# A change to a kernel

A Trainium2 kernel in raw Bass. Each change is traced through the code before it is run; then its result is given, and at the end why.

## The inputs

From the reference program:

~~~python
kernel_name = 'mk_conv_seq_d2_conv_nchw512_6e242d'
~~~

The reference program's inputs, by name, type and shape:

~~~text
x: float32 [2, 512, 48, 48]
L0_conv_gn_w: float32 [512]
L0_conv_gn_b: float32 [512]
L0_conv_qkv_w: float32 [1536, 512]
L0_conv_qkv_b: float32 [1536]
L0_conv_proj_w: float32 [512, 512]
L0_conv_proj_b: float32 [512]
L1_conv_Wq: float32 [576, 512]
L1_conv_Wk: float32 [576, 512]
L1_conv_Wv: float32 [512, 512]
L1_conv_Wout: float32 [512, 512]
L1_conv_bout: float32 [512]
~~~

## The kernel

This version passes the check below. Parts that the changes do not touch are left out, as marked.

~~~python
from contextlib import ExitStack
import concourse.bass as bass
from concourse import mybir
F32 = mybir.dt.float32
ALU = mybir.AluOpType
ACT = mybir.ActivationFunctionType
AX = mybir.AxisListType
P = 128
SIDE = 48
B, C, HW = 2, 512, SIDE * SIDE
T = B * HW
CT = C // P
D = 64
PAIRS = C // (2 * D)
GROUP = C // 32
CH = 384
NCH = T // CH
TT = CH // P
KT = HW // P
JB = HW // CH
KC = KT // 3
NB = B * PAIRS * JB
SCALE = float(D) ** -0.5
GN_EPS = 1e-5
NORM_STEPS = 10
SHIFT_DVE = 208
SHIFT_LAG, EXP_LAG, PV_LAG, PAIR_LAG, DEN_LAG = 7, 9, 10, 10, 11
TURN_AT, BROADCAST_AT = 0, 1
PV_COPY_AT, DEN_COPY_AT, DEN_TURN_AT, DEN_SPREAD_AT, STORE_AT = 3, 5, 2, 3, 3
def is_block(t, *numbers):
    return isinstance(t, int) and t in numbers
def sb_(ctx, nc, name, shape, dt=F32):
    return ctx.enter_context(nc.sbuf_tensor(name, shape, dt))
def norm_buffers(ctx, nc, psum, x_sb, par, gmat):
    N = B * CT
    gn = {"x": x_sb, "par": par, "gmat": gmat, "mean": psum[:, 6, 0:N], "pvar": psum[:, 7, 0:N],
          "stats": sb_(ctx, nc, "gn_stats", [P, N, JB, 6]), "mv": sb_(ctx, nc, "gn_mv", [P, N, 2])}
    for name in ("dif", "var", "sd", "rstd", "tmp", "scale", "shift"):
        gn[name] = sb_(ctx, nc, f"gn_{name}", [P, N])
    for name in ("parts_done", "tiles_done", "mean_mm", "dev_done", "var_mm", "var_done", "root_done", "step"):
        gn[name + "_sem"] = ctx.enter_context(nc.semaphore(name))
    gn["x_in"] = [ctx.enter_context(nc.semaphore(f"x_in{n}")) for n in range(N)]
    return gn
def norm_part(nc, dve, gn, n, j):
    b, c = divmod(n, CT)
    if j == 0:
        dve.wait_ge(gn["x_in"][n], 16)
    nc.vector.bn_stats(gn["stats"][:, n, j, :], gn["x"][:, c, b * HW + j * CH:b * HW + (j + 1) * CH])\
        .then_inc(gn["parts_done_sem"], 1)
def norm_tiles(nc, dve, gn, b):
    dve.wait_ge(gn["parts_done_sem"], CT * JB * (b + 1))
    for n in range(b * CT, (b + 1) * CT):
        nc.vector.bn_aggr(gn["mv"][:, n, :], gn["stats"][:, n, :, :]).then_inc(gn["tiles_done_sem"], 1)
def norm_mean(nc, pe, gn, b):
    s = slice(b * CT, (b + 1) * CT)
    pe.wait_ge(gn["tiles_done_sem"], CT * (b + 1))
    nc.tensor.matmul(gn["mean"][:, s], gn["gmat"], gn["mv"][:, s, 0], start=True, stop=True)\
        .then_inc(gn["mean_mm_sem"], 1)
def norm_variance(nc, pe, gn, b):
    s = slice(b * CT, (b + 1) * CT)
    pe.wait_ge(gn["dev_done_sem"], b + 1)
    nc.tensor.matmul(gn["pvar"][:, s], gn["gmat"], gn["var"][:, s], start=True, stop=True)\
        .then_inc(gn["var_mm_sem"], 1)
def norm_root(nc, act, gn, b):
    s = slice(b * CT, (b + 1) * CT)
    act.wait_ge(gn["var_done_sem"], b + 1)
    nc.scalar.activation(gn["sd"][:, s], gn["var"][:, s], ACT.Sqrt).then_inc(gn["root_done_sem"], 1)
def norm_scale(nc, dve, gn, b):
    s = slice(b * CT, (b + 1) * CT)
    dif, var, sd, rs, tmp = [gn[k][:, s] for k in ("dif", "var", "sd", "rstd", "tmp")]
    mean, pvar, scale, shift = [gn[k][:, s] for k in ("mean", "pvar", "scale", "shift")]
    step = gn["step_sem"]
    done = [b * NORM_STEPS]
    def in_turn(ins):
        done[0] += 1
        ins.then_inc(step, 1)
        dve.wait_ge(step, done[0])
    dve.wait_ge(gn["tiles_done_sem"], CT * (b + 1))
    dve.wait_ge(gn["mean_mm_sem"], b + 1)
    in_turn(nc.vector.tensor_tensor(dif, gn["mv"][:, s, 0], mean, ALU.subtract))
    in_turn(nc.vector.tensor_tensor(tmp, dif, dif, ALU.mult))
    nc.vector.tensor_tensor(var, tmp, gn["mv"][:, s, 1], ALU.add).then_inc(gn["dev_done_sem"], 1)
    dve.wait_ge(gn["var_mm_sem"], b + 1)
    nc.vector.tensor_scalar(var, pvar, GN_EPS, None, ALU.add).then_inc(gn["var_done_sem"], 1)
    dve.wait_ge(gn["root_done_sem"], b + 1)
    dve.wait_ge(gn["var_done_sem"], b + 1)
    in_turn(nc.vector.reciprocal(rs, sd))
    in_turn(nc.vector.tensor_tensor(tmp, rs, rs, ALU.mult))
    in_turn(nc.vector.tensor_tensor(tmp, tmp, var, ALU.mult))
    in_turn(nc.vector.tensor_scalar(tmp, tmp, -0.5, 1.5, ALU.mult, ALU.add))
    in_turn(nc.vector.tensor_tensor(rs, rs, tmp, ALU.mult))
    in_turn(nc.vector.tensor_tensor(scale, rs, gn["par"]["gn_w"], ALU.mult))
    in_turn(nc.vector.tensor_tensor(tmp, scale, mean, ALU.mult))
    in_turn(nc.vector.tensor_tensor(shift, gn["par"]["gn_b"], tmp, ALU.subtract))
    assert done[0] == (b + 1) * NORM_STEPS
def first_norm_stage(nc, gn, x_d, small, weights, w_in):
    with ExitStack() as ctx:
        small_in = ctx.enter_context(nc.semaphore("small_in"))
        block = ctx.enter_context(nc.Block())
        @block.sync
        def _(sp):
            def load_x(n):
                b, c = divmod(n, CT)
                sp.dma_start(gn["x"][:, c, b * HW:(b + 1) * HW],
                             x_d[c * P:(c + 1) * P, b * HW:(b + 1) * HW]).then_inc(gn["x_in"][n], 16)
            for n in range(CT):
                load_x(n)
                if n == 0:
                    for dst, src in small:
                        sp.dma_start(dst, src).then_inc(small_in, 16)
            for n, (dst, src) in enumerate(weights):
                sp.dma_start(dst, src).then_inc(w_in[n], 16)
            for n in range(CT, B * CT):
                load_x(n)
        @block.tensor
        def _(pe):
            pe.wait_ge(small_in, 16 * len(small))
            norm_mean(nc, pe, gn, 0)
            norm_variance(nc, pe, gn, 0)
        @block.scalar
        def _(act):
            norm_root(nc, act, gn, 0)
        @block.vector
        def _(dve):
            for n in range(CT):
                for j in range(JB):
                    norm_part(nc, dve, gn, n, j)
            norm_tiles(nc, dve, gn, 0)
            norm_scale(nc, dve, gn, 0)
def out_projection(nc, bank, w, att):
    for c in range(CT):
        mm = nc.tensor.matmul(bank, w[c], att[:, c, :], start=(c == 0), stop=(c == CT - 1))
    return mm
def qkv_stage(nc, name, psum, bufs, weights, w_in, qkv, norm=None, out_proj=None):
    with ExitStack() as ctx:
        def sem(n):
            return ctx.enter_context(nc.semaphore(f"{name}_{n}"))
# ... lines 138 to 154 left out
        MT = 2 * CT
        def qk_bank(m):
            return psum[:, m % 4, 0:CH]
        def v_bank(p, tt):
            return psum[:, 4 + (TT * p + tt) % 2, 0:C]
        def out_bank(m):
            return psum[:, 6 + m % 2, 0:CH]
        def tokens(i):
            return bass.ds(i * CH, CH)
        def pairs_of_chunks(engine, pair):
            pair(0, False)
            with engine.Fori(1, NCH // 2 - 1) as it:
                pair(it, False)
            pair(NCH // 2 - 1, True)
        def add_embedding(engine, m):
            rows = bufs["emb_parts"][:, m, 0:SIDE].unsqueeze(2).broadcast_to([P, SIDE, SIDE])
            cols = bufs["emb_parts"][:, m, SIDE:2 * SIDE].unsqueeze(1).broadcast_to([P, SIDE, SIDE])
            return engine.tensor_tensor(bufs["emb_table"][:, m, :].rearrange("p (h w) -> p h w", h=SIDE),
                                        rows, cols, ALU.add)
        @block.sync
        def _(sp):
            def load_att(i, p):
                sp.dma_start(att[p][:, :, :], out_proj["att"].rearrange("(c p) t -> p c t", p=P)[:, :, tokens(i)])\
                    .then_inc(att_in[p], 16)
            def load_res(i, p):
                sp.dma_start(res[p][:, :, :], out_proj["res"].rearrange("(c p) t -> p c t", p=P)[:, :, tokens(i)])\
                    .then_inc(res_in[p], 16)
            for dst, src, signal in weights:
                sp.dma_start(dst, src).then_inc(signal, 16)
            if out_proj:
                load_att(1, 1)
                load_res(1, 1)
            def pair(it, last):
                for p in range(2):
                    i = 2 * it + p
                    if out_proj:
                        if not last:
                            sp.wait_ge(out_mm, CT * (i + 1))
                            load_att(i + 2, p)
                        sp.wait_ge(xc_ready, CT * (i + 1))
                        if not last:
                            load_res(i + 2, p)
                        sp.dma_start(out_proj["dst"].rearrange("(c p) t -> p c t", p=P)[:, :, tokens(i)],
                                     xc[p][:, :, :]).then_inc(x_stored[p], 16)
                    for half, stored in ((0, q_stored), (1, k_stored)):
                        sp.wait_ge(qk_out, MT * i + CT * (half + 1))
                        sp.dma_start(qkv["qk"].rearrange("m p t -> p m t")[:, half * CT:(half + 1) * CT, tokens(i)],
                                     qk[half][:, :, :]).then_inc(stored, 16)
                    sp.wait_ge(v_done, TT * (i + 1))
                    sp.dma_start(qkv["v"][tokens(i), :].rearrange("(a p) d -> p a d", p=P),
                                 vo[p][:, :, :]).then_inc(v_stored[p], 16)
            pairs_of_chunks(sp, pair)
            for p in range(2):
                if out_proj:
                    sp.wait_ge(x_stored[p], 16 * (NCH // 2))
                sp.wait_ge(v_stored[p], 16 * (NCH // 2))
            sp.wait_ge(q_stored, 16 * NCH)
            sp.wait_ge(k_stored, 16 * NCH)
        @block.tensor
        def _(pe):
            def out_tiles(i, p):
                pe.wait_ge(att_in[p], 16 * (i // 2 + 1))
                for m in range(CT):
                    if m >= 2:
                        pe.wait_ge(xc_ready, CT * i + m - 1)
                    elif m == 0 and not is_block(i, 0):
                        pe.wait_ge(xc_ready, CT * i)
                    w = [out_proj["w"][:, c, m * P:(m + 1) * P] for c in range(CT)]
                    out_projection(nc, out_bank(m), w, att[p]).then_inc(out_mm, 1)
            if emb:
                pe.wait_ge(w_in[emb["w_at"]], 16)
                pe.wait_ge(w_in[emb["x_at"]], 16)
                for m in range(MT):
                    mm = nc.tensor.matmul(psum[:, 4 + m // 4, (m % 4) * P:(m % 4) * P + 2 * SIDE],
                                          emb["w"][:, m * P:(m + 1) * P], emb["x"][:, :], start=True, stop=True)
                mm.then_inc(emb_mm, 1)
            if out_proj:
                pe.wait_ge(w_in[out_proj["w_at"]], 16)
                out_tiles(0, 0)
            pe.wait_ge(w_in[qkv["w_at"]], 16)
            def pair(it, last):
                for p in range(2):
                    i = 2 * it + p
                    pe.wait_ge(xc_ready, CT * (i + 1))
                    for m in range(MT):
                        if m >= 4:
                            pe.wait_ge(qk_out, MT * i + m - 3)
                        elif m == 0 and not is_block(i, 0):
                            pe.wait_ge(qk_out, MT * i)
                        for c in range(CT):
                            mm = nc.tensor.matmul(qk_bank(m), qkv["w"][:, c, m * P:(m + 1) * P], xc[p][:, c, :],
                                                  start=(c == 0), stop=(c == CT - 1))
                        mm.then_inc(qk_mm, 1)
                    if norm and is_block(i, 1):
                        norm_mean(nc, pe, norm, 1)
                    if out_proj and not (last and p == 1):
                        out_tiles(i + 1, 1 - p)
                    if is_block(i, 0):
                        pe.wait_ge(w_in[qkv["wv_at"]], 16)
                        if emb:
                            pe.wait_ge(emb_copied, 1)
                    for tt in range(TT):
                        if tt >= 2:
                            pe.wait_ge(v_done, TT * i + tt - 1)
                        elif tt == 0 and not is_block(i, 0):
                            pe.wait_ge(v_done, TT * i)
                        for c in range(CT):
                            mm = nc.tensor.matmul(v_bank(p, tt), xc[p][:, c, tt * P:(tt + 1) * P], qkv["wv"][:, c, :],
                                                  start=(c == 0), stop=(c == CT - 1))
                        mm.then_inc(v_mm, 1)
                        if norm and is_block(i, 1) and tt == 0:
                            norm_variance(nc, pe, norm, 1)
            pairs_of_chunks(pe, pair)
        @block.scalar
        def _(act):
            if emb:
                act.wait_ge(emb_mm, 1)
                nc.scalar.activation(bufs["emb_parts"][:, :, :].rearrange("p (a m) t -> p a m t", a=2),
                                     psum[:, 4:6, :].rearrange("p a (m t) -> p a m t", m=4)[:, :, :, 0:2 * SIDE],
                                     ACT.Copy).then_inc(emb_copied, 1)
            def pair(it, last):
                for p in range(2):
                    i = 2 * it + p
                    for m in range(MT):
                        half, mt = divmod(m, CT)
                        if mt == 0 and not is_block(i, 0):
                            act.wait_ge((q_stored, k_stored)[half], 16 * i)
                        act.wait_ge(qk_mm, MT * i + m + 1)
                        nc.scalar.activation(qk[half][:, mt, :], qk_bank(m), ACT.Identity, bias=bias[:, m:m + 1])\
                            .then_inc(qk_out, 1)
                    if norm and is_block(i, 1):
                        norm_root(nc, act, norm, 1)
            if not emb:
                pairs_of_chunks(act, pair)
        @block.gpsimd
        def _(pool):
            if emb:
                pool.wait_ge(emb_copied, 1)
                for m in range(1, MT, 2):
                    add_embedding(nc.gpsimd, m).then_inc(emb_pool, 1)
        @block.vector
        def _(dve):
# ... lines 297 to 322 left out
            def pair(it, last):
                for p in range(2):
# ... lines 325 to 344 left out
                    for tt in range(TT):
                        if tt == 0 and not is_block(i, 0, 1):
                            dve.wait_ge(v_stored[p], 16 * it)
                        dve.wait_ge(v_mm, TT * i + tt + 1)
                        if bv is not None and is_block(i, 0):
                            dve.wait_ge(w_in[qkv["bv_at"]], 16)
                        if bv is not None:
                            d = nc.vector.tensor_tensor(vo[p][:, tt, :], v_bank(p, tt), bv[:, :], ALU.add)
                        else:
                            d = nc.vector.tensor_copy(vo[p][:, tt, :], v_bank(p, tt))
                        d.then_inc(v_done, 1)
            def emb_of(i, m):
                return bufs["emb_table"][:, m, bass.ds(i % JB * CH, CH)]
            pairs_of_chunks(dve, pair)
def output_stage(nc, name, psum, bufs, early, bias, att_d, res_d, out_d):
    with ExitStack() as ctx:
        def sem(n):
            return ctx.enter_context(nc.semaphore(f"{name}_{n}"))
# ... lines 363 to 365 left out
        res_in = [early["res_in"], sem("res_in1")]
        out_mm, summed = sem("out_mm"), sem("summed")
        stored = [sem(f"stored{p}") for p in range(2)]
        block = ctx.enter_context(nc.Block())
        def rows(d, i):
            return d.rearrange("(c p) t -> p c t", p=P)[:, :, bass.ds(i * CH, CH)]
        def bank(p, m):
            return psum[:, CT * p + m, 0:CH]
        @block.sync
        def _(sp):
            sp.dma_start(att[1][:, :, :], rows(att_d, 1)).then_inc(att_in[1], 16)
            sp.dma_start(res[1][:, :, :], rows(res_d, 1)).then_inc(res_in[1], 16)
            with sp.Fori(0, NCH // 2 - 1) as it:
                for p in range(2):
                    i = 2 * it + p
                    sp.wait_ge(out_mm, CT * (i + 1))
                    sp.dma_start(att[p][:, :, :], rows(att_d, i + 2)).then_inc(att_in[p], 16)
                    sp.wait_ge(summed, CT * (i + 1))
                    sp.dma_start(res[p][:, :, :], rows(res_d, i + 2)).then_inc(res_in[p], 16)
        @block.scalar
        def _(act):
            with act.Fori(0, NCH // 2) as it:
                for p in range(2):
                    act.wait_ge(summed, CT * (2 * it + p + 1))
                    act.dma_start(rows(out_d, 2 * it + p), xc[p][:, :, :]).then_inc(stored[p], 16)
            for p in range(2):
                act.wait_ge(stored[p], 16 * (NCH // 2))
        @block.tensor
        def _(pe):
            pe.wait_ge(w_in, 16)
            def pair(it):
                for p in range(2):
                    i = 2 * it + p
                    pe.wait_ge(att_in[p], 16 * (it + 1))
                    if not is_block(i, 0, 1):
                        pe.wait_ge(summed, CT * (i - 1))
                    for m in range(CT):
                        out_projection(nc, bank(p, m), [w[:, c, m * P:(m + 1) * P] for c in range(CT)], att[p])\
                            .then_inc(out_mm, 1)
            pair(0)
            with pe.Fori(1, NCH // 2) as it:
                pair(it)
        @block.vector
        def _(dve):
            def pair(it):
                for p in range(2):
                    i = 2 * it + p
                    dve.wait_ge(res_in[p], 16 * (it + 1))
                    if not is_block(i, 0, 1):
                        dve.wait_ge(stored[p], 16 * it)
                    for m in range(CT):
                        dve.wait_ge(out_mm, CT * i + m + 1)
                        nc.vector.scalar_tensor_tensor(out=xc[p][:, m, :], in0=bank(p, m), scalar=bias[:, m:m + 1],
                                                       in1=res[p][:, m, :], op0=ALU.add, op1=ALU.add)\
                            .then_inc(summed, 1)
            pair(0)
            with dve.Fori(1, NCH // 2) as it:
                pair(it)
def attention_stage(nc, name, psum, bufs, qk_d, v_d, att_d, next_loads):
    with ExitStack() as ctx:
        def sem(n):
            return ctx.enter_context(nc.semaphore(f"{name}_{n}"))
        kst, qst, vst, prob = bufs["kst"], bufs["qst"], bufs["vst"], bufs["prob"]
        run, fold, mx, mcol = bufs["run"], bufs["fold"], bufs["mx"], bufs["mcol"]
        den, dsum, dcol, dwide = bufs["den"], bufs["dsum"], bufs["dcol"], bufs["dwide"]
        pvr, ob, two_tiles = bufs["pvr"], bufs["ob"], bufs["two_tiles"]
        ones, ident = bufs["ones"], bufs["ident"]
        q_in = [sem(f"q_in{p}") for p in range(2)]
        k_in = [sem(f"k_in{c}") for c in range(KC)]
        v_in = [sem(f"v_in{c}") for c in range(KC)]
        scored = sem("scored")
        copied = sem("copied")
        maxed = sem("maxed")
        folded = sem("folded")
        turned = sem("turned")
        reduced = sem("reduced")
        broadcast = sem("broadcast")
        mx_ready = sem("mx_ready")
        dve_shifted, pool_shifted = sem("dve_shifted"), sem("pool_shifted")
        exp_done = sem("exp_done")
        paired = sem("paired")
        pv_done = sem("pv_done")
        den_copied, pv_copied = sem("den_copied"), sem("pv_copied")
        den_turned, den_summed, inverted = sem("den_turned"), sem("den_summed"), sem("inverted")
        widened, spread = sem("widened"), sem("spread")
        normed = sem("normed")
        stored = [sem(f"stored{p}") for p in range(2)]
        block = ctx.enter_context(nc.Block())
        def slot(t, s):
            return KT * t + s + 1
        def scored_count(g):
            return 2 * KT + g
        def pv_count(t, c):
            return 2 * KC + KC * t + c + 1
        def maxed_count(t, s):
            return (KT - 2) * t + s - 1
        def group(t, c):
            return KC * t + c + 1
        def before(t, n):
            return isinstance(t, int) and t < n
        def live(t):
            return not isinstance(t, int) or 0 <= t < NB
        def last(t):
            return isinstance(t, int) and t == NB - 1
        def s_banks(k):
            return psum[:, 2 * k:2 * k + 2, :]
        pv_bank = psum[:, 6, 0:CH]
        den_bank = psum[:, 7, 0:CH]
        def behind(t, par, c, lag):
            d = (lag - c + KC - 1) // KC
            return t - d, (par + d) % 2, c - lag + d * KC
        def shift_part(engine, par, c, q0, q1):
            x = prob[par][:, :, 3 * c:3 * c + 3, q0:q1]
            m = mx[par][:, :, q0:q1].unsqueeze(2).broadcast_to([P, 2, 3, q1 - q0])
            return engine.tensor_tensor(x, x, m, ALU.subtract)
        def blocks(engine, body):
            for t in range(4):
                body(t, t % 2)
            with engine.Fori(0, (NB - 4) // 2) as it:
                for p in range(2):
                    body(2 * it + 4 + p, p)
            for t in range(NB, NB + 3):
                body(t, t % 2)
        @block.sync
        def _(sp):
            with sp.Fori(0, B) as b, sp.Fori(0, PAIRS) as hp:
                pair = b * PAIRS + hp
                for j in range(JB):
                    t = pair * JB + j
                    sp.wait_ge(scored, scored_count(slot(t - 2, KT - 1)))
                    sp.dma_start(
                        qst[j % 2][:, :],
                        qk_d[bass.ds(hp, 1), :, bass.ds(b * HW + j * CH, CH)].rearrange("m p t -> p (m t)"))\
                        .then_inc(q_in[j % 2], 16)
                    if j == 0:
                        for c in range(KC):
                            sp.wait_ge(scored, scored_count(slot(t - 1, 3 * c + 2)))
                            sp.dma_start(
                                kst[:, c * CH:(c + 1) * CH],
                                qk_d[bass.ds(PAIRS + hp, 1), :, bass.ds(b * HW + c * CH, CH)]
                                .rearrange("m p t -> p (m t)")).then_inc(k_in[c], 16)
                    if j == 1:
                        for c in range(KC):
                            sp.wait_ge(pv_done, pv_count(t - 2, c))
                            sp.dma_start(
                                vst[:, 3 * c:3 * c + 3, :],
                                v_d[bass.ds(b * HW + c * CH, CH), bass.ds(hp * P, P)]
                                .rearrange("(a p) d -> p a d", p=P)).then_inc(v_in[c], 16)
            for p in range(2):
                sp.wait_ge(stored[p], 16 * (NB // (2 * B)))
            for dst, src, signal in next_loads:
                sp.dma_start(dst, src).then_inc(signal, 16)
        @block.tensor
        def _(pe):
            pe.sem_inc(scored, 2 * KT)
            pe.sem_inc(pv_done, 2 * KC)
            def bank_free(t, c, k):
                if c > 0 or not before(t, 1):
                    pe.wait_ge(copied, slot(t, 3 * (c - 1) + k) if live(t) else slot(NB - 1, KT - 1))
                if c == BROADCAST_AT + 1 and not before(t, 1) and live(t - 1):
                    pe.wait_ge(mx_ready, 3 * (t - 1) + k + 1)
            def spare_free(t, c):
                if c == DEN_TURN_AT + 1 and not before(t, 3) and live(t - 3):
                    pe.wait_ge(den_summed, 2 * (t - 2))
                if c == DEN_SPREAD_AT + 1 and not before(t, 3) and live(t - 3):
                    pe.wait_ge(normed, 3 * (t - 2))
            def turn(t):
                pe.wait_ge(folded, t + 1)
                for e in range(2):
                    for r in range(3):
                        mm = nc.tensor.transpose(psum[:, 2 * r + e, CH:512], fold[:, e, r * P:(r + 1) * P], ident)
                mm.then_inc(turned, 1)
            def broadcast_max(t):
                pe.wait_ge(reduced, 3 * (t + 1))
                for e in range(2):
                    for r in range(3):
                        mm = nc.tensor.transpose(psum[:, 2 * r + e, CH:512],
                                                 mcol[:, e, r:r + 1].broadcast_to([P, P]), ident)
                mm.then_inc(broadcast, 1)
            def turn_den(t):
                pe.wait_ge(den_copied, t + 1)
                for r in range(3):
                    mm = nc.tensor.transpose(psum[:, 3 + r, CH:512], den[:, r * P:(r + 1) * P], ident)
                mm.then_inc(den_turned, 1)
            def spread_den(t):
                pe.wait_ge(widened, t + 1)
                for r in range(3):
                    mm = nc.tensor.transpose(psum[:, 2 * r, CH:512], dwide[:, r, :], ident)
                mm.then_inc(spread, 1)
            def scores(t, par, c, k):
                if c == 0 and k == 0:
                    pe.wait_ge(q_in[par], 16 * (t // 2 + 1))
                if k == 0:
                    pe.wait_ge(k_in[c], 16 * (t // JB + 1))
                for e in range(2):
                    rows = slice(e * D, (e + 1) * D)
                    mm = nc.tensor.matmul(psum[:, 2 * k + e, 0:CH], kst[rows, (3 * c + k) * P:(3 * c + k + 1) * P],
                                          qst[par][rows, :], start=True, stop=True, tile_position=(e * D, 0))
                mm.then_inc(scored, 1)
            def weigh(t, par, c):
                if c == 0 and not before(t, 1):
                    pe.wait_ge(pv_copied, t)
                pe.wait_ge(v_in[c], 16 * (t // JB + 1))
                pe.wait_ge(exp_done, 2 * group(t, c))
                for kt in range(3 * c, 3 * c + 3):
                    for d in range(0, P, 32):
                        mm = nc.tensor.matmul(psum[d:d + 32, 6, 0:CH], vst[:, kt, d:d + 32],
                                              prob[par][:, d // D, kt, :], start=(kt == 0), stop=(kt == KT - 1),
                                              tile_position=(0, d))
                return mm
            def add_keys(t, par, c):
                if c == 0 and not before(t, 1):
                    pe.wait_ge(den_copied, t)
                if last(t):
                    rounds = [[prob[par][:, e, 3 * c + i, :] for e in range(2) for i in tiles] for tiles in ((0, 1), (2,))]
                else:
                    pe.wait_ge(paired, group(t, c))
                    rounds = [[x for e in range(2) for x in (two_tiles[c % 2][:, e, :], prob[par][:, e, 3 * c + 2, :])]]
                for n, tiles in enumerate(rounds):
                    for i, tile in enumerate(tiles):
                        r = i * P // len(tiles)
                        mm = nc.tensor.matmul(psum[r:r + 32, 7, 0:CH], ones[:, :], tile, start=(c == 0 and n == 0),
                                              stop=(c == KC - 1 and (n == len(rounds) - 1 or r % D > 0)), tile_position=(0, r))
                return mm
            def body(t, par):
                for c in range(KC):
                    spare_free(t, c)
                    if c == TURN_AT and not before(t, 1) and live(t - 1):
                        bank_free(t, c, 2)
                        turn(t - 1)
                    if c == BROADCAST_AT and not before(t, 1) and live(t - 1):
                        bank_free(t, c, 2)
                        broadcast_max(t - 1)
                    if c == DEN_TURN_AT and not before(t, 3) and live(t - 3):
                        bank_free(t, c, 2)
                        turn_den(t - 3)
                    if c == DEN_SPREAD_AT and not before(t, 3) and live(t - 3):
                        bank_free(t, c, 2)
                        spread_den(t - 3)
                    if live(t):
                        for k in range(3):
                            bank_free(t, c, k)
                            scores(t, par, c, k)
                    tv, pv, cv = behind(t, par, c, PV_LAG)
                    td, pd, cd = behind(t, par, c, DEN_LAG)
                    mm = None
                    if live(tv):
                        mm = weigh(tv, pv, cv)
                    if live(td):
                        mm = add_keys(td, pd, cd)
                    if mm is not None:
                        mm.then_inc(pv_done, 1)
            blocks(pe, body)
        @block.scalar
        def _(act):
            def copy(t, par, s):
                c, k = divmod(s, 3)
                if s < 2:
                    act.wait_ge(scored, scored_count(slot(t, s)))
                else:
                    act.wait_ge(maxed, maxed_count(t, s))
                if c == TURN_AT and not before(t, 1):
                    act.wait_ge(reduced, 3 * (t - 1) + k + 1)
                if not before(t, 2):
                    act.wait_ge(pv_done, pv_count(t - 2, c + 1))
                nc.scalar.activation(prob[par][:, :, s, :], s_banks(k)[:, :, 0:CH], ACT.Copy).then_inc(copied, 1)
            def copy_max(t, par, r):
                if r == 0:
                    act.wait_ge(broadcast, t + 1)
                    if not before(t, 2):
                        act.wait_ge(dve_shifted, group(t - 2, KC - 1))
                        act.wait_ge(pool_shifted, group(t - 2, KC - 1))
                nc.scalar.activation(mx[par][:, :, r * P:(r + 1) * P], s_banks(r)[:, :, CH:512], ACT.Copy)\
                    .then_inc(mx_ready, 1)
            def exponential(t, par, c, e):
                act.wait_ge(dve_shifted, group(t, c))
                if not last(t):
                    act.wait_ge(pool_shifted, group(t, c))
                x = prob[par][:, e, 3 * c:3 * c + 3, :]
                nc.scalar.activation(x, x, ACT.Exp, scale=SCALE).then_inc(exp_done, 1)
            def copy_weighted(t):
                act.wait_ge(pv_done, pv_count(t, KC - 1))
                if not before(t, 1):
                    act.wait_ge(normed, 3 * t)
                nc.scalar.activation(pvr[:, :], pv_bank, ACT.Copy).then_inc(pv_copied, 1)
            def copy_den(t):
                act.wait_ge(pv_done, pv_count(t, KC))
                if not before(t, 1):
                    act.wait_ge(den_turned, t)
                nc.scalar.activation(den[:, :], den_bank, ACT.Copy).then_inc(den_copied, 1)
            def widen(t):
                act.wait_ge(inverted, t + 1)
                if not before(t, 1):
                    act.wait_ge(spread, t)
                nc.scalar.activation(dwide.rearrange("p r (e i) -> p r e i", e=2),
                                     dcol[:, :, :].unsqueeze(3).broadcast_to([P, 3, 2, D]), ACT.Copy)\
                    .then_inc(widened, 1)
            def store(t, par):
                pair = t // JB
                pair_row, j_off = (pair % PAIRS) * P, (pair // PAIRS) * HW + (t % JB) * CH
                act.wait_ge(normed, 3 * (t + 1))
                act.dma_start(att_d[bass.ds(pair_row, P), bass.ds(j_off, CH)], ob[par][:, :])\
                    .then_inc(stored[par], 16)
            def body(t, par):
                for c in range(KC):
                    te, pe_, ce = behind(t, par, c, EXP_LAG)
                    if c == DEN_COPY_AT and not before(t, 2) and live(t - 2):
                        copy_den(t - 2)
                    for k in range(3):
                        if k == 2 and c == DEN_TURN_AT and not before(t, 3) and live(t - 3):
                            widen(t - 3)
                        if live(t):
                            copy(t, par, 3 * c + k)
                        if c == BROADCAST_AT and not before(t, 1) and live(t - 1):
                            copy_max(t - 1, 1 - par, k)
                    for e in range(2):
                        if live(te):
                            exponential(te, pe_, ce, e)
                        if e == 0 and c == PV_COPY_AT and not before(t, 2) and live(t - 2):
                            copy_weighted(t - 2)
                    if c == STORE_AT and not before(t, 3) and live(t - 3):
                        store(t - 3, 1 - par)
            blocks(act, body)
            for p in range(2):
                act.wait_ge(stored[p], 16 * (NB // 2))
        @block.gpsimd
        def _(pool):
            def body(t, par):
                for c in range(KC):
                    if c == 0:
                        pool.wait_ge(mx_ready, 3 * (t + 1))
                    pool.wait_ge(copied, slot(t, 3 * c + 2))
                    pool.wait_ge(dve_shifted, group(t, c))
                    shift_part(nc.gpsimd, par, c, SHIFT_DVE, CH).then_inc(pool_shifted, 1)
            with pool.Fori(0, NB // 2 - 1) as it:
                for par in range(2):
                    body(2 * it + par, par)
            body(NB - 2, 0)
        @block.vector
        def _(dve):
            def reduce(t, r):
                dve.wait_ge(turned, t + 1)
                if live(t + 1):
                    dve.wait_ge(scored, scored_count(slot(t + 1, 3 * TURN_AT + r)))
                if not before(t, 1):
                    dve.wait_ge(broadcast, t)
                nc.vector.tensor_reduce(mcol[:, :, r], s_banks(r)[:, :, CH:512], AX.X, ALU.max).then_inc(reduced, 1)
            def maximum(t, par, s):
                r = run[s % 2]
                dve.wait_ge(scored, scored_count(slot(t, s)))
                if s < 4:
                    dve.wait_ge(copied, slot(t, s - 2))
                    if not before(t, 1):
                        dve.wait_ge(folded, t)
                    other = prob[par][:, :, s - 2, :]
                else:
                    dve.wait_ge(maxed, maxed_count(t, s - 2))
                    other = r[:, :, :]
                nc.vector.tensor_tensor(r[:, :, :], s_banks(s % 3)[:, :, 0:CH], other, ALU.max).then_inc(maxed, 1)
            def fold_slots(t):
                dve.wait_ge(maxed, maxed_count(t, KT - 1))
                if not before(t, 1):
                    dve.wait_ge(turned, t)
                nc.vector.tensor_tensor(fold[:, :, :], run[0][:, :, :], run[1][:, :, :], ALU.max).then_inc(folded, 1)
            def pair_tiles(t, par, c):
                dve.wait_ge(exp_done, 2 * group(t, c))
                if c >= 2 or not before(t, 1):
                    dve.wait_ge(pv_done, pv_count(t, c - 1))
                nc.vector.tensor_tensor(two_tiles[c % 2][:, :, :], prob[par][:, :, 3 * c, :],
                                        prob[par][:, :, 3 * c + 1, :], ALU.add).then_inc(paired, 1)
            def shift(t, par, c):
                if c == 0:
                    dve.wait_ge(mx_ready, 3 * (t + 1))
                dve.wait_ge(copied, slot(t, 3 * c + 2))
                shift_part(nc.vector, par, c, 0, CH if last(t) else SHIFT_DVE).then_inc(dve_shifted, 1)
            def sum_den(t, k):
                parts = slice(0, 1) if k == 1 else slice(1, 3)
                dve.wait_ge(den_turned, t + 1)
                if live(t + 3):
                    dve.wait_ge(scored, scored_count(slot(t + 3, 3 * DEN_TURN_AT + k)))
                if not before(t, 1):
                    dve.wait_ge(inverted, t)
                groups = psum[:, 3:6, CH:512].rearrange("p r (e o i) -> p r e o i", e=2, o=2)[:, parts, :, :, 0]
                nc.vector.tensor_reduce(dsum[:, parts, :], groups, AX.X, ALU.add).then_inc(den_summed, 1)
            def invert(t):
                dve.wait_ge(den_summed, 2 * (t + 1))
                if not before(t, 1):
                    dve.wait_ge(widened, t)
                nc.vector.reciprocal(dcol[:, :, :], dsum[:, :, :]).then_inc(inverted, 1)
            def norm(t, par, r):
                q = slice(r * P, (r + 1) * P)
                dve.wait_ge(spread, t + 1)
                if live(t + 3):
                    dve.wait_ge(scored, scored_count(slot(t + 3, 3 * DEN_SPREAD_AT + r)))
                dve.wait_ge(pv_copied, t + 1)
                if not before(t, 2):
                    dve.wait_ge(stored[par], 16 * (t // 2))
                nc.vector.tensor_tensor(ob[par][:, q], psum[:, 2 * r, CH:512], pvr[:, q], ALU.mult).then_inc(normed, 1)
            def body(t, par):
                for c in range(KC):
                    for k in range(3):
                        if c == TURN_AT and not before(t, 1) and live(t - 1):
                            reduce(t - 1, k)
                        if c == DEN_TURN_AT and k > 0 and not before(t, 3) and live(t - 3):
                            sum_den(t - 3, k)
                            if k == 2:
                                invert(t - 3)
                        if c == DEN_SPREAD_AT and not before(t, 3) and live(t - 3):
                            norm(t - 3, 1 - par, k)
                        if 3 * c + k >= 2 and live(t):
                            maximum(t, par, 3 * c + k)
                    if c == KC - 1 and live(t):
                        fold_slots(t)
                    tp, pp, cp = behind(t, par, c, PAIR_LAG)
                    if live(tp) and not last(tp):
                        pair_tiles(tp, pp, cp)
                    ts, ps, cs = behind(t, par, c, SHIFT_LAG)
                    if live(ts):
                        shift(ts, ps, cs)
            blocks(dve, body)
def program(nc, x, params, qkv_w, qkv_bv, proj_w, w1, w1v, w1e, wout, emb, consts, out):
    def dram(name, shape, dt=F32):
        return nc.dram_tensor(name, shape, dt, kind="Internal").ap()
    qk_d = dram("qk_scratch", (2 * CT, P, T))
    v_d = dram("v_scratch", (T, C))
    att_d = dram("att_scratch", (C, T))
    h_d = dram("h_scratch", (C, T))
    with ExitStack() as ctx:
        const_sb = sb_(ctx, nc, "const_sb", [P, 32 + 2 * P])
        par_sb = sb_(ctx, nc, "par_sb", [P, 2 * CT + 2 * CT + CT + CT])
        ones, gmat, ident = const_sb[:, 0:32], const_sb[:, 32:32 + P], const_sb[:, 32 + P:32 + 2 * P]
        par = {"gn_w": par_sb[:, 0:CT], "gn_b": par_sb[:, CT:2 * CT], "qkv_b": par_sb[:, 2 * CT:4 * CT],
               "proj_b": par_sb[:, 4 * CT:5 * CT], "bout": par_sb[:, 5 * CT:6 * CT]}
        def weights(w):
            return w.rearrange("(c p) n -> p c n", p=P)
        def chunk_bufs(c2, stage, early, qkv):
            def two(name, shape):
                return [sb_(c2, nc, f"{name}{i}_{stage}", shape) for i in range(2)]
            def second(name):
                return sb_(c2, nc, f"{name}1_{stage}", [P, CT, CH])
            return {"xc": two("xc", [P, CT, CH]),
                    "att": [early["att"], second("attc")] if early else None,
                    "res": [early["res"], second("resc")] if early else None,
                    "qk": two("qk", [P, CT, CH]) if qkv else None,
                    "vo": two("vo", [P, TT, C]) if qkv else None}
        def rows(d, i):
            return d.rearrange("(c p) t -> p c t", p=P)[:, :, i * CH:(i + 1) * CH]
        def early_loads(c1, stage, w, res_d):
            early = {"w": sb_(c1, nc, f"wo_{stage}", [P, CT, C]), "att": sb_(c1, nc, f"attc0_{stage}", [P, CT, CH]),
                     "res": sb_(c1, nc, f"resc0_{stage}", [P, CT, CH])}
            for signal in ("w_in", "att_in", "res_in"):
                early[signal] = c1.enter_context(nc.semaphore(f"{signal}_{stage}"))
            return early, [(early["w"][:, :, :], weights(w), early["w_in"]),
                           (early["att"][:, :, :], rows(att_d, 0), early["att_in"]),
                           (early["res"][:, :, :], rows(res_d, 0), early["res_in"])]
        def attention(layer, next_loads):
            with ExitStack() as c2:
                psum = c2.enter_context(nc.psum_tensor(f"psum_att{layer}", [P, 8, 512], F32))
                def two(name, shape, dt=F32):
                    return [sb_(c2, nc, f"{name}{i}_{layer}", shape, dt) for i in range(2)]
# ... lines 826 to 835 left out
        def semaphores(c1, stage, n):
            return [c1.enter_context(nc.semaphore(f"w_in{i}_{stage}")) for i in range(n)]
        with ExitStack() as c1:
# ... lines 839 to 841 left out
            psum = c1.enter_context(nc.psum_tensor("psum_0", [P, 8, 512], F32))
# ... lines 843 to 845 left out
            first_norm_stage(nc, gn, x, [(const_sb[:, :], consts), (par_sb[:, :], params)],
                             [(wq[:, :, 0:2 * C], w[:, :, 0:2 * C]), (wq[:, :, 2 * C:3 * C], w[:, :, 2 * C:3 * C]),
                              (bv[:, :], qkv_bv.partition_broadcast(P))], w_in)
            qkv_stage(nc, "l0", psum, chunk_bufs(c1, "l0", None, True), [], w_in,
                      {"w": wq[:, :, 0:2 * C], "w_at": 0, "wv": wq[:, :, 2 * C:3 * C], "wv_at": 1,
                       "bias": par["qkv_b"], "bv": bv, "bv_at": 2, "emb": None, "qk": qk_d, "v": v_d}, norm=gn)
        with ExitStack() as c1:
            early, loads = early_loads(c1, "l1", proj_w, x)
# ... lines 854 to 862 left out
            psum = c1.enter_context(nc.psum_tensor("psum_1", [P, 8, 512], F32))
            qkv_stage(nc, "l1", psum, bufs,
                      [(wq[:, :, :], weights(w1), wq_in), (wv[:, :, :], weights(w1v), wv_in)],
                      [we_in, em_in, early["w_in"], wq_in, wv_in],
                      {"w": wq, "w_at": 3, "wv": wv, "wv_at": 4, "bias": None, "bv": None,
                       "emb": {"w": we, "w_at": 0, "x": em, "x_at": 1}, "qk": qk_d, "v": v_d},
                      out_proj={"w": early["w"], "w_at": 2, "bias": par["proj_b"], "att": att_d, "res": x,
                                "dst": h_d, "early": early})
        with ExitStack() as c1:
            early, loads = early_loads(c1, "l2", wout, h_d)
            attention(1, loads)
            psum = c1.enter_context(nc.psum_tensor("psum_2", [P, 8, 512], F32))
            output_stage(nc, "l2", psum, chunk_bufs(c1, "l2", early, False), early, par["bout"], att_d, h_d, out)
def position_embedding(np):
# ... lines 877 to 879 left out
    lx[0] = -2.0
    lx = lx.reshape(side, n).T * np.arange(1, n + 1, dtype=f)[:, None]
    freq = np.stack([np.cos(lx), np.sin(lx)], 1).reshape(2 * n, side)
    xx = np.arange(0, n * side, dtype=f).reshape(side, n).T
    th = (np.arange(n, dtype=f) + f(0.5))[:, None] * xx / f(side * n) * f(6.283185307179586)
    time = np.stack([np.cos(th), np.sin(th)], 1).reshape(2 * n, side)
    e = np.zeros((P, 2 * side), f)
# ... lines 887 to 889 left out
def constants(np):
    f = np.float32
    g = np.kron(np.eye(P // GROUP, dtype=f), np.full((GROUP, GROUP), 1.0 / GROUP, f))
    return np.ascontiguousarray(np.concatenate([np.ones((P, 32), f), g, np.eye(P, dtype=f)], 1))
def kernel(x, L0_conv_gn_w, L0_conv_gn_b, L0_conv_qkv_w, L0_conv_qkv_b, L0_conv_proj_w, L0_conv_proj_b,
# ... lines 895 to 898 left out
    def cols(v):
        return np.asarray(v).reshape(-1, P).T
# ... lines 901 to 919 left out
    ins = {k[3:]: nc.dram_tensor(k, v.shape, F32, kind="ExternalInput").ap() for k, v in arrays.items()}
    out = nc.dram_tensor("out_y", (C, T), F32, kind="ExternalOutput").ap()
# ... lines 922 to 926 left out
~~~

## The check

Each version is built for the chip and then run in the instruction-level simulator with its race detector on. The run must end, and the outputs must be finite and agree with the reference within bounds. A version can fail by a data race, a semaphore race, a deadlock, NaN or inf, wrong values, a read of memory that it has not written, or a refusal by the build. The simulator fills memory that was never written with NaN and refuses most reads of bytes that still belong to an earlier tile.

## Change 1, to the kernel above

~~~diff
--- before.py
+++ after.py
@@ -24,9 +24,9 @@
 GN_EPS = 1e-5
 NORM_STEPS = 10
 SHIFT_DVE = 208
-SHIFT_LAG, EXP_LAG, PV_LAG, PAIR_LAG, DEN_LAG = 7, 9, 10, 10, 11
+SHIFT_LAG, EXP_LAG, PAIR_LAG, PV_LAG = 8, 9, 10, 11
 TURN_AT, BROADCAST_AT = 0, 1
-PV_COPY_AT, DEN_COPY_AT, DEN_TURN_AT, DEN_SPREAD_AT, STORE_AT = 3, 5, 2, 3, 3
+PV_COPY_AT, DEN_TURN_AT, DEN_SPREAD_AT, STORE_AT = 4, 3, 4, 4
 def is_block(t, *numbers):
     return isinstance(t, int) and t in numbers
 def sb_(ctx, nc, name, shape, dt=F32):
@@ -444,7 +444,7 @@
         dve_shifted, pool_shifted = sem("dve_shifted"), sem("pool_shifted")
         exp_done = sem("exp_done")
         paired = sem("paired")
-        pv_done = sem("pv_done")
+        weighed, pv_done = sem("weighed"), sem("pv_done")
         den_copied, pv_copied = sem("den_copied"), sem("pv_copied")
         den_turned, den_summed, inverted = sem("den_turned"), sem("den_summed"), sem("inverted")
         widened, spread = sem("widened"), sem("spread")
@@ -572,7 +572,8 @@
                         mm = nc.tensor.matmul(psum[d:d + 32, 6, 0:CH], vst[:, kt, d:d + 32],
                                               prob[par][:, d // D, kt, :], start=(kt == 0), stop=(kt == KT - 1),
                                               tile_position=(0, d))
-                return mm
+                if c == KC - 1:
+                    mm.then_inc(weighed, 1)
             def add_keys(t, par, c):
                 if c == 0 and not before(t, 1):
                     pe.wait_ge(den_copied, t)
@@ -586,7 +587,7 @@
                         r = i * P // len(tiles)
                         mm = nc.tensor.matmul(psum[r:r + 32, 7, 0:CH], ones[:, :], tile, start=(c == 0 and n == 0),
                                               stop=(c == KC - 1 and (n == len(rounds) - 1 or r % D > 0)), tile_position=(0, r))
-                return mm
+                mm.then_inc(pv_done, 1)
             def body(t, par):
                 for c in range(KC):
                     spare_free(t, c)
@@ -607,14 +608,9 @@
                             bank_free(t, c, k)
                             scores(t, par, c, k)
                     tv, pv, cv = behind(t, par, c, PV_LAG)
-                    td, pd, cd = behind(t, par, c, DEN_LAG)
-                    mm = None
                     if live(tv):
-                        mm = weigh(tv, pv, cv)
-                    if live(td):
-                        mm = add_keys(td, pd, cd)
-                    if mm is not None:
-                        mm.then_inc(pv_done, 1)
+                        weigh(tv, pv, cv)
+                        add_keys(tv, pv, cv)
             blocks(pe, body)
         @block.scalar
         def _(act):
@@ -627,7 +623,7 @@
                 if c == TURN_AT and not before(t, 1):
                     act.wait_ge(reduced, 3 * (t - 1) + k + 1)
                 if not before(t, 2):
-                    act.wait_ge(pv_done, pv_count(t - 2, c + 1))
+                    act.wait_ge(pv_done, pv_count(t - 2, c))
                 nc.scalar.activation(prob[par][:, :, s, :], s_banks(k)[:, :, 0:CH], ACT.Copy).then_inc(copied, 1)
             def copy_max(t, par, r):
                 if r == 0:
@@ -644,12 +640,12 @@
                 x = prob[par][:, e, 3 * c:3 * c + 3, :]
                 nc.scalar.activation(x, x, ACT.Exp, scale=SCALE).then_inc(exp_done, 1)
             def copy_weighted(t):
-                act.wait_ge(pv_done, pv_count(t, KC - 1))
+                act.wait_ge(weighed, t + 1)
                 if not before(t, 1):
                     act.wait_ge(normed, 3 * t)
                 nc.scalar.activation(pvr[:, :], pv_bank, ACT.Copy).then_inc(pv_copied, 1)
             def copy_den(t):
-                act.wait_ge(pv_done, pv_count(t, KC))
+                act.wait_ge(pv_done, pv_count(t, KC - 1))
                 if not before(t, 1):
                     act.wait_ge(den_turned, t)
                 nc.scalar.activation(den[:, :], den_bank, ACT.Copy).then_inc(den_copied, 1)
@@ -669,8 +665,6 @@
             def body(t, par):
                 for c in range(KC):
                     te, pe_, ce = behind(t, par, c, EXP_LAG)
-                    if c == DEN_COPY_AT and not before(t, 2) and live(t - 2):
-                        copy_den(t - 2)
                     for k in range(3):
                         if k == 2 and c == DEN_TURN_AT and not before(t, 3) and live(t - 3):
                             widen(t - 3)
@@ -683,6 +677,8 @@
                             exponential(te, pe_, ce, e)
                         if e == 0 and c == PV_COPY_AT and not before(t, 2) and live(t - 2):
                             copy_weighted(t - 2)
+                    if c == PV_COPY_AT and not before(t, 2) and live(t - 2):
+                        copy_den(t - 2)
                     if c == STORE_AT and not before(t, 3) and live(t - 3):
                         store(t - 3, 1 - par)
             blocks(act, body)
@@ -730,7 +726,7 @@
             def pair_tiles(t, par, c):
                 dve.wait_ge(exp_done, 2 * group(t, c))
                 if c >= 2 or not before(t, 1):
-                    dve.wait_ge(pv_done, pv_count(t, c - 1))
+                    dve.wait_ge(pv_done, pv_count(t, c - 2))
                 nc.vector.tensor_tensor(two_tiles[c % 2][:, :, :], prob[par][:, :, 3 * c, :],
                                         prob[par][:, :, 3 * c + 1, :], ALU.add).then_inc(paired, 1)
             def shift(t, par, c):
~~~

### Trace

1. The hunks, in the diff's order.
   - Constants: SHIFT_LAG 7→8, PV_LAG 10→11, `DEN_LAG` removed. PV_COPY_AT 3→4, DEN_TURN_AT 2→3, DEN_SPREAD_AT 3→4, STORE_AT 3→4, `DEN_COPY_AT` removed.
   - New semaphore `weighed`.
   - `weigh` increments `weighed` at its last chunk; `add_keys` increments `pv_done` (PSUM banks 6 and 7).
   - PE `body` runs both on one group.
   - `copy` waits `pv_count(t - 2, c)` before overwriting `prob`.
   - `copy_weighted` waits `weighed`; `copy_den` waits `pv_count(t, KC - 1)`.
   - `copy_den` moves to the end of step c=4.
   - `pair_tiles` waits `pv_count(t, c - 2)` for `two_tiles`.

2. Sizes: KT=18, KC=6, NB=48. Number a step as n=6t+c. ACT exponentiates group n-9, DVE pairs n-10 and shifts n-8, and PE weighs and sums n-11. At c=0..4, PE handles (t-2, c+1); at c=5, it handles (t-1, 0).

3. Does the `pv_done` count still match? It starts at 12 and rises once per group, after `add_keys`. After (0,0) it is 13 = `pv_count(0,0)`; after (47,5) it is 300 = `pv_count(47,5)`. Each value now means that the matmuls of both functions are done, since the Trainium skill's TensorE page has matmuls complete in program order. `copy` of (t,c) overwrites chunk c of t-2 and waits for exactly that chunk. At t=1, `copy` has no such wait and `prob[1]` has no earlier reader.

4. Is `two_tiles[c % 2]` free? Its last reader is `add_keys` two groups earlier. For c=0 the wait is 12+6t-1 = `pv_count(t-1,4)`, the right group. SP's V reload at j=1 waits `pv_count(t-2,c)`, the last block of the previous pair, so that also holds.

5. Do `pvr` and `den` take finished banks? `weighed` reaches t+1 after the chunk-5 matmuls of block t, and `copy_weighted` waits for that. `copy_den` waits for the last `add_keys`. PE next starts bank 6 only at `pv_copied` ≥ t and bank 7 only at `den_copied` ≥ t. Both copies have one increment per block.

6. Can the new order lock up? PE step n needs exp group n-11 (ACT step n-2) and pair group n-11 (DVE step n-1). That pair needs exp (ACT n-2) and `pv_done` of n-13 (PE n-2). Exp of n-9 at ACT step n needs shift at DVE n-1. The shift of (t-1,0) is at c=2, after `copy_max` at c=1. ACT `copy(t,c)` needs PE step n-1. At c=3, `widen(t-3)` needs `invert`, which needs scores (t,11), which need only `copied` (t,8). At c=4, `copy_weighted` needs norm of t-3, which needs `spread`, already enabled by `widen` at c=3. No cycle appears.

7. The draining steps: at t=50, `store(47)` runs at c=4 after `norm` at c=4. At t=49, c=4, the last weigh and `add_keys` of block 47 run, and `copy_weighted(47)` and `copy_den(47)` follow there. `last(47)` skips pairing and uses `prob` directly, after `exp_done`. Counts reach their ends.

8. Are the spare columns `CH:512` free in the steady part? `turn_den(t-3)` at c=3 writes `psum[:, 3 + r, CH:512]`. Earlier tenants are the broadcast columns written at c=1 and read by ACT `copy_max`. At c=2, `bank_free(t,2,k)` before each `scores` waits `mx_ready` ≥ 3(t-1)+k+1, so all three reads are done before c=3. For t=20, k=2, this is 60. Then `spare_free(t,4)` waits `den_summed` before `spread_den`, and `spare_free(t,5)` waits `normed`. These close for every live t.

9. What about t=48, where scores stop? The `mx_ready` wait stands only in `bank_free` under `c == BROADCAST_AT + 1`, which is c=2. In PE `body(48)`, `if live(t)` is false, so no `scores` call reaches it. Before the change, DEN_TURN_AT was 2, so `turn_den(45)` was preceded by `bank_free(48, 2, 2)`, waiting for `mx_ready` ≥ 3·47+3 = 144. Now `turn_den(45)` is preceded by `bank_free(48, 3, 2)`, which waits only for `copied` ≥ `slot(47,17)` = 864, an ACT copy in step (47,5). No `bank_free` with c=2 is called at t=48.

10. Does another wait order it indirectly? PE (48,1) runs `broadcast_max(47)`, writing banks 0 to 5 at `CH:512`. ACT (48,1) runs `copy_max(47, 1, k)`, reading banks 2k and 2k+1 at the same columns.
    - PE then handles group (46,2) at c=1 and (46,3) at c=2. The latter needs exp (46,3), issued at ACT (48,0), before `copy_max`.
    - It also needs `paired` (46,3), from DVE (48,1), which depends on that exp and `pv_done` (46,1). The shift in DVE (48,1) comes after the pair and is for (46,5), so no `mx_ready` for block 47 is waited on there; the shift of block 47 is at DVE (48,2).
    - `turn_den(45)` waits `den_copied` ≥ 46, from ACT (47,4).
    - `spare_free(48,3)` matches neither c=4 nor c=5.
    
    The first PE wait that covers `copy_max(47)` is exp (46,4), issued at the end of ACT (48,1), used by `weigh` after `turn_den` in step (48,3).

11. So `turn_den(45)` writes banks 3, 4 and 5, columns 384 to 511, with nothing ordering it after `copy_max(47)` reads of banks 3 (k=1) and 4, 5 (k=2). It is the same bytes, and an overlap would be the TensorE-write against ScalarE-read bank collision of the Trainium skill's PSUM page. In likely timing the ACT reads end first because 32 matmuls stand between, so values may well be right; the ordering is absent regardless.

12. Other neighbours: `norm` reads bank 2r before DVE's `maximum(t,12+r)`, and ACT's copy of that slot waits `maxed`, so ACT and DVE stay apart. `spread_den` at t=48, c=4 comes after `weigh(46,4)` and `den_summed`, so it is ordered after `copy_max`. Partly left-out `attention` sets up buffers only as far as the printed lines show; no new buffer is named.

13. Weighing: counts, buffers and progress hold. The fault met is the lost `mx_ready` wait in drain block 48, present on every schedule as a missing order and independent of values. The forecast is a PSUM data race between `turn_den(45)` and `copy_max(47)`. The remaining doubt is whether the detector reports accesses that are unordered yet distant in time.

Verdict before the run: it fails with a data race (chance of passing: 17 in 100).

### Result

The version failed with a data race.

~~~text
PsumBankConflict: PSUM bank conflict (core 0): PE WRITE(psum_att0) and the earlier Activation READ(psum_att0) both use PSUM bank 3, partitions 0-31, and nothing orders them: the earlier instruction is Activation instruction #1847 and engine PE is only synchronized with Activation instructions through #1845.
Prior Instruction I-3510 : ACT Activation out=[dt.float32@mx1_0_set+128:[[768, 128], [384, 2], [1, 128]]] in=[dt.float32@psum_att0_set+1408:[[4096, 128], [512, 2], [1, 128]], 0, 1, 0] func=ActivationFunctionType.Copy  update:S[att0_mx_ready]++1
Current Instruction I-2558 :  PE Matmult wait:S[att0_den_copied]>=46 out=[dt.float32@psum_att0_set+1920:[[4096, 128], [1, 128]]] in=[dt.float32@const_sb_set+160:[[288, 128], [1, 128]], dt.float32@den_0_set:[[384, 128], [1, 128]]] start_tensor_calc=True stop_tensor_calc=True is_transpose=True tile_size=(128, 128) tile_position=(0, 0) 
~~~

## Trying a fix

Steps 9 to 11 found this. PE I-2558 is the `turn_den(45)` transpose with `den_copied` >= 46. ACT #1847 is the `copy_max(47, 1, 1)` read of banks 2 and 3, and PE is synchronized only through #1845. The repair must restore the `mx_ready` wait of 144 in drain.

~~~diff
--- before.py
+++ after.py
@@ -545,4 +545,6 @@
             def turn_den(t):
                 pe.wait_ge(den_copied, t + 1)
+                if not live(t + 3):
+                    pe.wait_ge(mx_ready, 3 * NB)
                 for r in range(3):
                     mm = nc.tensor.transpose(psum[:, 3 + r, CH:512], den[:, r * P:(r + 1) * P], ident)
~~~

All 144 `mx_ready` increments end with `copy_max(47)` in ACT step (48,1), which needs only `broadcast_max(47)` from PE (48,1) and earlier shifts, so the wait before `turn_den(45)` can be met. It covers banks 3, 4 and 5. Blocks 49 and 50 ask for the same final count. Later spare-column writes stay behind `den_summed` and `normed`. The remaining risk is a second drain fault that the first report hid. Chance of passing: 90 in 100.

The patched version passed the check.

The pass confirms that the missing order was `mx_ready` and that the drain still completes with a wait for 144; the patched version was not run on a chip. The patch cures the fault. `turn_den(45)` gives up a possible overlap with `copy_max(47)`, as it did before the change. For `turn_den(46)` and `turn_den(47)` the wait adds no order, since PE has already seen 144. `bank_free` is another place where the wait could stand.

## Why change 1 failed

PE and ACT accesses to one PSUM bank and quadrant must not run at the same time, and the Trainium skill's PSUM page asks for a semaphore guard between them. The detector asks for that order even where the times lie apart. Before the change, with `DEN_TURN_AT` at 2, `bank_free(48, 2, 2)` supplied the order in the drain, although block 48 has no scores.

On a chip, an overlap would raise a collision error and could corrupt the read. Whether the 32 matmuls in between always keep them apart is not run.

The trace in hindsight. The forecast was right. Steps 9 and 10 decided it: the `mx_ready` wait is lost in block 48, and the first covering PE wait comes after `turn_den`. The run also settles the doubt of step 13: the detector reports a missing order without needing the accesses to overlap in time.

Step 6 says that scores (t,11) "need only `copied` (t,8)". That is false: on the PE queue they also stand behind `turn_den(t - 3)`, which waits for `den_copied` ≥ t-2, and behind `k_in[3]`. ACT meets that `den_copied` at (t-1, c=4), so no lock follows from it.

The recounts 864, 144, 300 and 32 hold, and the patched version ran to its end, in line with step 6's finding of no cycle.

To carry over. When a stage offset in a software pipeline moves, redo the drain iterations by hand. A wait guarded by one exact step, such as `c == BROADCAST_AT + 1`, may be reached in live blocks only through work that the drain skips, leaving a reused PSUM column unordered.
